# A change to a kernel

A Trainium2 kernel in raw Bass. Each change is traced through the code before it is run; then its result is given, and at the end why.

## The inputs

The reference program's inputs, by name, type and shape:

~~~text
x: float32 [6250, 256]
src: int32 [106250]
dst: int32 [106250]
L0_gnn_W1: float32 [256, 256]
L0_gnn_al1: float32 [2, 128]
L0_gnn_ar1: float32 [2, 128]
L0_gnn_b1: float32 [2, 128]
L0_gnn_W2: float32 [256, 256]
L0_gnn_al2: float32 [1, 256]
L0_gnn_ar2: float32 [1, 256]
L0_gnn_b2: float32 [1, 256]
L0_ffn_W_fx: float32 [256, 512]
L0_ffn_b_fx: float32 [512]
L0_ffn_W_x: float32 [256, 512]
L0_ffn_b_x: float32 [512]
L0_ffn_W_slice: float32 [64, 64]
L0_ffn_b_slice: float32 [64]
L0_ffn_W_q: float32 [64, 64]
L0_ffn_W_k: float32 [64, 64]
L0_ffn_W_v: float32 [64, 64]
L0_ffn_W_out: float32 [512, 256]
L0_ffn_b_out: float32 [256]
L0_ffn_temperature: float32 [1, 8, 1, 1]
L1_gnn_g0: float32 [256]
L1_gnn_b0: float32 [256]
L1_gnn_W1a: float32 [256, 256]
L1_gnn_b1a: float32 [256]
L1_gnn_g1: float32 [256]
L1_gnn_bt1: float32 [256]
L1_gnn_W1b: float32 [256, 256]
L1_gnn_b1b: float32 [256]
L1_gnn_W2a: float32 [256, 256]
L1_gnn_b2a: float32 [256]
L1_gnn_g2: float32 [256]
L1_gnn_bt2: float32 [256]
L1_gnn_W2b: float32 [256, 256]
L1_gnn_b2b: float32 [256]
L1_ffn_weight: float32 [256, 256]
L1_ffn_bias: float32 [256]
~~~

## The kernel

This version passes the check below. Parts that the changes do not touch are left out, as marked.

~~~python
import numpy as np
from contextlib import ExitStack
import concourse.bass as bass
from concourse import mybir
F32 = mybir.dt.float32
BF16 = mybir.dt.bfloat16
I32 = mybir.dt.int32
ALU = mybir.AluOpType
ACT = mybir.ActivationFunctionType
AX = mybir.AxisListType
N = 6250
D = 256
E = 106250
P = 128
# ... lines 15 to 21 left out
GS = 8
NG = -(-(-(-E // P) + NB) // GS)
RING = 4
TC = -(-NG * GS // P)
SK = TC * P
# ... lines 27 to 70 left out
class Core:
    def __init__(self, nc, stack):
# ... lines 73 to 96 left out
        self.psum = stack.enter_context(nc.psum_tensor("psum", [P, 4096], F32))
# ... lines 98 to 102 left out
    def bank(self, n, width=512):
        return self.psum[:, n * 512:n * 512 + width]
# ... lines 105 to 109 left out
    for before, after in zip(made, made[1:] + [None]):
# ... lines 111 to 133 left out
EARLY = 1
# ... lines 135 to 154 left out
def plan_steps(nc, core, src, dst, x, w1, al1, ar1, table):
# ... lines 156 to 179 left out
    tile_i, blk_off = scratch(TC, I32), scratch(TC)
# ... lines 181 to 185 left out
    with ExitStack() as st:
# ... lines 187 to 211 left out
        def _(dve):
# ... lines 213 to 217 left out
            nc.vector.tensor_scalar(place_key[0:NB, :], core.part[0:NB, :], float(NB - 1), float(1 << 20), ALU.is_ge, ALU.mult)
# ... lines 219 to 225 left out
            for b in range(1, NB + 1):
                ge(dve, less_summed, b - 4)
                nc.vector.tensor_scalar(less[b % 4][0:EP, :], blk[0:EP, :], float(b), None, ALU.is_lt).then_inc(less_set, 1)
            attention_columns(nc, core, dve, H1, gat1_weights(core), w_in)
            for q in range(EARLY):
# ... lines 231 to 239 left out
            dve.wait_ge(rooted, EARLY)
            nc.vector.reciprocal(core.moments[:, 0:EARLY * CH, 2:3], core.moments[:, 0:EARLY * CH, 1:2])
# ... lines 242 to 244 left out
        def _(act):
# ... lines 246 to 252 left out
            for q in range(EARLY):
# ... lines 254 to 264 left out
                last.then_inc(less_summed, 1)
            pe.wait_ge(counted, 1)
            pe.wait_ge(total_set, 1)
            nc.tensor.matmul(core.bank(0, 1)[0:NB, :], core.ident[:, 0:NB], total, start=True, stop=True)
            nc.tensor.matmul(core.bank(1, 1)[0:NB, :], core.ident[:, 64:64 + NB], total, start=True, stop=True)
            nc.tensor.matmul(core.bank(3, 1)[0:1, :], disorder[0:EP, :], core.ones[0:EP, 0:1], start=True, stop=True)
    with ExitStack() as st:
        keys_set, keys_wide, ranks_set, ranked, reached_set, brow_summed = sems(
            nc, st, "keys_set keys_wide ranks_set ranked reached_set brow_summed")
        block = st.enter_context(nc.Block())
        @block.vector
        def _(dve):
            nc.vector.tensor_copy(bound_i[0:NB, 0:1], core.bank(0, 1)[0:NB, :])
            nc.vector.tensor_copy(bound_i[0:NB, 1:2], core.bank(1, 1)[0:NB, :])
            nc.vector.tensor_scalar(core.unordered[:], core.bank(3, 1)[0:1, :], 1.0, None, ALU.min)
            dve.drain()
            nc.vector.tensor_single_scalar(tile_i[0:NB, 0:2], bound_i[0:NB, :], P.bit_length() - 1, ALU.arith_shift_right)
            dve.drain()
            nc.vector.tensor_copy(bound[0:NB, :], tile_i[0:NB, 0:2])
            nc.vector.tensor_copy(block_tile[0:NB, 0:1], core.part[0:NB, :])
            nc.vector.memset(shrink[0:NB, :], 0.0)
            dve.drain()
            nc.vector.scalar_tensor_tensor(size[0:NB, :], bound[0:NB, 1:2], 1.0, bound[0:NB, 0:1], ALU.add, ALU.subtract)
            nc.vector.tensor_copy(block_tile[0:NB, 1:2], bound[0:NB, 0:1])
            dve.drain()
            nc.vector.scalar_tensor_tensor(key[0:NB, :], size[0:NB, :], 64.0, place_key[0:NB, :], ALU.mult, ALU.add)
            nc.vector.tensor_scalar(shrink[0:NB, 1:2], size[0:NB, :], -1.0, None, ALU.mult)
            dve.drain()
            nc.vector.tensor_scalar(key_diag[0:NB, :], core.ident[0:NB, 0:NB], key[0:NB, 0:1], None, ALU.mult)\
                .then_inc(keys_set, 1)
            dve.wait_ge(keys_wide, 1)
            nc.vector.tensor_scalar(smaller[0:NB, :], core.bank(4, NB)[0:NB, :], key[0:NB, 0:1], 0.0, ALU.is_lt, ALU.add,
                                    accum_out=rank[0:NB, :])
            dve.drain()
            nc.vector.tensor_scalar(takes[0:NB, :], core.iota_col[0:NB, 0:NB], rank[0:NB, 0:1], None, ALU.is_equal)
            nc.vector.tensor_scalar(later[0:NB, :], core.iota_col[0:NB, 0:NB], rank[0:NB, 0:1], None, ALU.is_gt)
            nc.vector.tensor_scalar(takes_prev[0:NB, 1:NB], core.iota_col[0:NB, 0:NB - 1], rank[0:NB, 0:1], None, ALU.is_equal)
            nc.vector.memset(takes_prev[0:NB, 0:1], 0.0)
            dve.drain()
            nc.vector.tensor_tensor(smaller[0:NB, :], takes[0:NB, :], takes_prev[0:NB, :], ALU.subtract).then_inc(ranks_set, 1)
            dve.wait_ge(ranked, 1)
            nc.vector.tensor_copy(steps_by[0:NB, :], core.bank(5, 2)[0:NB, :])
            nc.vector.tensor_copy(first_step[0:NB, :], core.bank(6, 1)[0:NB, :])
            nc.vector.tensor_scalar(core.order_at[:, :, 0:1].rearrange("o b n -> o (b n)"), core.bank(7, NB)[0:1, :], float(OWN), None,
                                    ALU.mult)
            nc.vector.tensor_scalar(core.order_at[:, :, 1:2].rearrange("o b n -> o (b n)"), core.bank(7, NB)[0:1, :], float(ACW),
                                    float(AGG0), ALU.mult, ALU.add)
            dve.drain()
            nc.vector.tensor_scalar(block_wide[0:NB, :], core.ones[0:NB, :], steps_by[0:NB, 0:1], None, ALU.mult)
            nc.vector.tensor_scalar(reached[0:NB, :], k_idx[0:NB, :], first_step[0:NB, 0:1], None, ALU.is_ge)\
                .then_inc(reached_set, 1)
            dve.wait_ge(brow_summed, 1)
            nc.vector.tensor_copy(brow.rearrange("p (a k) -> p a k", a=2),
                                  core.psum[:, 512:512 + 2 * 512].rearrange("p (a k) -> p a k", a=2)[:, :, 0:SK // 2])
            nc.vector.tensor_tensor(trow[0:1].rearrange("p (a k) -> p a k", a=2), k_idx[0:1].rearrange("p (a k) -> p a k", a=2),
                                    core.psum[0:1, 4 * 512:6 * 512].rearrange("p (a k) -> p a k", a=2)[:, :, 0:SK // 2], ALU.add)
            dve.drain()
            nc.vector.tensor_tensor(core.step_same[:, 1:SK], brow[:, 1:SK], brow[:, 0:SK - 1], ALU.is_equal)
            nc.vector.memset(core.step_same[:, 0:1], 0.0)
            nc.vector.tensor_scalar(core.step_at[:], brow[0:1, :], float(ACW), float(AGG0), ALU.mult, ALU.add)
            nc.vector.tensor_scalar(core.step_sel[:], brow[0:NB, :], core.part[0:NB, 0:1], None, ALU.is_equal)
            dve.drain()
            nc.vector.tensor_scalar(core.step_reset[:], core.step_same[:], -1.0, FAR, ALU.add, ALU.mult)
        @block.tensor
        def _(pe):
            pe.wait_ge(keys_set, 1)
            nc.tensor.matmul(core.bank(4, NB)[0:NB, :], core.ones[0:NB, 0:NB], key_diag[0:NB, :], start=True, stop=True)\
                .then_inc(keys_wide, 1)
            pe.wait_ge(ranks_set, 1)
            nc.tensor.matmul(core.bank(5, 2)[0:NB, :], smaller[0:NB, :], block_tile[0:NB, :], start=True, stop=False)
            nc.tensor.matmul(core.bank(5, 2)[0:NB, :], takes_prev[0:NB, :], shrink[0:NB, :], start=False, stop=True)
            nc.tensor.matmul(core.bank(6, 1)[0:NB, :], later[0:NB, :], size[0:NB, :], start=True, stop=True)
            nc.tensor.matmul(core.bank(7, NB)[0:1, :], core.part[0:NB, 0:1], takes[0:NB, :], start=True, stop=True)\
                .then_inc(ranked, 1)
            pe.wait_ge(reached_set, 1)
            for a in range(2):
                half = reached[0:NB, a * (SK // 2):(a + 1) * (SK // 2)]
                nc.tensor.matmul(core.bank(1 + a, SK // 2), block_wide[0:NB, :], half, start=True, stop=True)
                last = nc.tensor.matmul(core.bank(4 + a, SK // 2)[0:1, :], steps_by[0:NB, 1:2], half, start=True, stop=True)
            last.then_inc(brow_summed, 1)
# ... lines 345 to 351 stand in the diff
        (turned, tiles_set, shifted, flipped, kept, moments_set, rooted, tile_set, tile_turned, tile_copied, product,
         row_set) = sems(nc, st, "turned tiles_set shifted flipped kept moments_set0 rooted0 g1_tile g1_tile_turned "
                                 "g1_tile_copied g1_product g1_row_set")
        stored = ring_sems(nc, st, "g1_stored", 4)
        rows_in = core.stack.enter_context(nc.semaphore("plan_rows_in"))
        block = st.enter_context(nc.Block())
        t_ps, b_ps = core.bank(0, TC), core.bank(1, TC)
        @block.tensor
        def _(pe):
            for c in range(TC):
                nc.tensor.matmul(t_ps[:, c:c + 1], trow[0:1, c * P:(c + 1) * P], core.ones[0:1, 0:1], start=True, stop=True)
                last = nc.tensor.matmul(b_ps[:, c:c + 1], brow[0:1, c * P:(c + 1) * P], core.ones[0:1, 0:1],
                                        start=True, stop=True)
            last.then_inc(turned, 1)
            for s in range(NB + 1):
                if s == FLIP_AT:
                    pe.wait_ge(shifted, 1)
                    for n, flip in enumerate((f_src, f_dst)):
                        for c in range(TC):
                            last = nc.tensor.transpose(core.psum[:, (2 + 2 * n) * 512 + c * P:(2 + 2 * n) * 512 + (c + 1) * P],
                                                       flip[:, c * P:(c + 1) * P], core.ident[:])
                    last.then_inc(flipped, 1)
                if s < NB:
                    pe.wait_ge(tile_set, s + 1)
                    ge(pe, tile_copied, s - 1)
                    for k in range(2):
                        last = nc.tensor.transpose(core.bank(s % 2)[:, k * P:(k + 1) * P],
                                                   xs[:, s * D + k * P:s * D + (k + 1) * P], core.ident[:])
                    last.then_inc(tile_turned, 1)
                if s >= 1:
                    b = s - 1
                    pe.wait_ge(tile_copied, b + 1)
                    ge(pe, row_set, b - 1)
                    for k in range(2):
                        last = nc.tensor.matmul(core.bank(6 + b % 2, D + 2 * H1), columns[:, b % 4, k], wk[:, k],
                                                start=(k == 0), stop=(k == 1))
                    last.then_inc(product, 1)
        @block.gpsimd
        def _(pool):
            pool.wait_ge(tiles_set, 1)
            pool.nop(nofuse=True)
            for c in range(TC):
                for got, part in ((g_src, src_rows), (g_dst, dst_rows)):
                    nc.gpsimd.indirect_dma_start(
                        got[:, c * P:(c + 1) * P], None, part,
                        bass.IndirectOffsetOnAxis(ap=tile_i[:, c:c + 1], axis=0)).then_inc(rows_in, 16)
# ... lines 398 to 407 stand in the diff
                    nc.vector.reciprocal(core.moments[:, q * CH:(q + 1) * CH, 2:3], core.moments[:, q * CH:(q + 1) * CH, 1:2])
                    dve.drain()
                for b in range(q * CH, (q + 1) * CH):
                    tile = xs[:, b * D:(b + 1) * D]
                    normalized(nc, core, tile, tile, b).then_inc(tile_set, 1)
                if q == CHAIN_AT - 1:
                    dve.wait_ge(rows_in, 32 * TC)
                    nc.vector.tensor_copy(f_src, g_src)
                    nc.vector.tensor_copy(f_dst, g_dst)
                    dve.drain()
                    for c in range(TC):
                        nc.vector.tensor_scalar(f_dst[:, c * P:(c + 1) * P], f_dst[:, c * P:(c + 1) * P],
                                                blk_off[:, c:c + 1], None, ALU.subtract)
                    dve.drain()
                    nc.vector.tensor_copy(b_dst, f_dst).then_inc(shifted, 1)
            dve.wait_ge(flipped, 1)
            nc.vector.tensor_copy(core.step_idx[:], core.psum[:, 2 * 512:2 * 512 + SK])
            nc.vector.tensor_copy(core.step_dst[:], core.psum[:, 4 * 512:4 * 512 + SK])
        @block.scalar
        def _(act):
            for s in range(NB + 2):
                if s < NB:
                    act.wait_ge(tile_turned, s + 1)
                    ge(act, product, s - 3)
                    nc.scalar.activation(columns[:, s % 4].rearrange("p c f -> p (c f)"), core.bank(s % 2, D), ACT.Copy)\
                        .then_inc(tile_copied, 1)
                if s >= 2:
                    b = s - 2
                    prod = core.bank(6 + b % 2, D + 2 * H1)
                    act.wait_ge(product, b + 1)
                    ge(act, stored[b % 4], b // 4 * 16)
                    nc.scalar.activation(rows[:, b % 4, 0:D + H1].rearrange("p (h c) -> p h c", h=H1)[:, :, 0:HD],
                                         prod[:, 0:D].rearrange("p (h c) -> p h c", h=H1), ACT.Copy)
                    nc.scalar.activation(rows[:, b % 4, D + H1:ROW1], prod[:, D:D + H1], ACT.Copy)
                    nc.scalar.activation(core.ends[:, :, b], prod[:, D:D + 2 * H1], ACT.Copy).then_inc(row_set, 1)
                if s in ROOT_AT:
                    q = ROOT_AT.index(s)
                    act.wait_ge(moments_set, q + 1)
                    chunk_root(nc, core, EARLY + q).then_inc(rooted, 1)
        @block.sync
        def _(sp):
            for b in range(NB):
                if b == FLIP_AT:
                    sp.wait_ge(shifted, 1)
                    sp.dma_start(core.dl_rows.rearrange("(c p) e -> p c e", p=P),
                                 b_dst.rearrange("p (c e) -> p c e", e=P)).then_inc(kept, 16)
                sp.wait_ge(row_set, b + 1)
                sp.dma_start(table[b * P:(b + 1) * P, :], rows[:, b % 4]).then_inc(stored[b % 4], 16)
            for r in range(4):
                sp.wait_ge(stored[r], 16 * ((NB + 3 - r) // 4))
            sp.wait_ge(kept, 16)
def bucket_edges(nc, core, src_rows, dst_rows, total):
    ROWS = -(-E // P)
    BU = NB + 1
    at = [0]
    def scratch(cols, dt=F32):
        view = core.work[:, at[0]:at[0] + cols]
        at[0] += cols
        return view if dt == F32 else view.bitcast(dt)
    rows_i = scratch(SK, I32), scratch(SK, I32)
    rows_f = scratch(SK), scratch(SK)
    edge = scratch(SK), scratch(SK)
    blk, blk_i = scratch(SK), scratch(SK, I32)
    earlier, free, firsts = scratch(P), scratch(BU), scratch(NB)
    hot, place, hit, spot = scratch(BU), scratch(BU), scratch(BU), scratch(1)
    spot_i, pay = scratch(1, I32), (scratch(1, I32), scratch(1, I32))
    assert at[0] <= RING * GS * ROW1
    with ExitStack() as st:
        rows_in, converted, turned, hot_set, ranked, spots_set = sems(
            nc, st, " ".join("bucket_" + n for n in "rows_in converted turned hot_set ranked spots_set".split()))
        placed = [core.stack.enter_context(nc.semaphore(f"edges_placed{n}")) for n in range(2)]
        block = st.enter_context(nc.Block())
        def flag(eng):
            return eng.value_load(core.unordered[0:1, 0:1])
        @block.sync
        def _(sp):
            with sp.If(flag(sp) > 0):
                for view, rows in zip(rows_i, (src_rows, dst_rows)):
                    for c in range(TC):
                        n = min(P, ET - c * P)
                        if c == TC - 1:
# ... lines 489 to 491 left out
        def _(dve):
# ... lines 493 to 509 left out
            with dve.If(flag(dve) > 0):
                for view in rows_i:
                    nc.vector.memset(view[:, (TC - 1) * P:], 0)
# ... lines 513 to 516 left out
                dve.wait_ge(rows_in, 32 * TC)
# ... lines 518 to 520 left out
                dve.wait_ge(turned, 1)
# ... lines 522 to 528 left out
                nc.vector.tensor_scalar(blk, blk_i, float(NB), None, ALU.min)
                nc.vector.tensor_copy(free[:, 0:NB], core.bank(1, NB))
                nc.vector.memset(free[:, NB:BU], float(E))
# ... lines 532 to 534 left out
        def _(pe):
# ... lines 536 to 539 left out
            with pe.If(flag(pe) > 0):
# ... lines 541 to 543 left out
                for n in range(2):
                    for c in range(TC):
# ... lines 546 to 548 left out
                last.then_inc(turned, 1)
# ... lines 550 to 563 left out
def dense_tiles(nc, name, core, weights, width, prepare, finish, store, func=ACT.Copy, side=None):
    lhs = core.work[:, 0:4 * D].rearrange("p (r c f) -> p r c f", r=4, c=2)
    turned = core.work[:, 4 * D:8 * D].rearrange("p (r c f) -> p r c f", r=4, c=2)
    SLOTS = NB + 3
    with ExitStack() as st:
# ... lines 569 to 592 left out
        def _(pe):
            def slot(s, c, t):
# ... lines 595 to 600 left out
                if in_range(s, 2, NB + 2):
# ... lines 602 to 604 left out
                    for k in range(2):
                        last = nc.tensor.matmul(core.bank(4 + r, width), turned[:, r, k], weights[k],
# ... lines 607 to 610 left out
        def _(act):
            def slot(s, c, t):
                act.wait_ge(tile_turned, s + 1)
                ge(act, product, s - 3)
                nc.scalar.activation(turned[:, c].rearrange("p c f -> p (c f)"), core.bank(c, D), func)\
# ... lines 616 to 679 left out
def spread_attention(nc, core, heads, w2=None, vecs2=None):
    sb = core.work
    turned = sb[0:NB, 0:heads * P].rearrange("b (h p) -> b h p", h=heads)
    small = sb[:, 1024:1024 + 256]
    with ExitStack() as st:
# ... lines 685 to 692 left out
        def _(dve):
# ... lines 694 to 700 left out
            for h in range(heads):
                last = nc.vector.tensor_copy(turned[:, h], core.bank(2, heads * P)[0:NB, h * P:(h + 1) * P])
# ... lines 703 to 721 left out
        def _(pe):
# ... lines 723 to 730 left out
            for h in range(heads):
                for a in range(2):
                    last = nc.tensor.matmul(core.bank(4 + 2 * h + a, SK // 2), turned[:, h],
                                            core.step_sel[:, a * (SK // 2):(a + 1) * (SK // 2)], start=True, stop=True)
                last.then_inc(er_spread, 1)
def edge_pass(nc, core, name, table, row, heads, attend):
# ... lines 737 to 760 left out
    TURNED = 3 - heads
    turned = core.psum[:, 0:TURNED * G4 * P].rearrange("p (r n) -> p r n", r=TURNED)
# ... lines 763 to 776 left out
    with ExitStack() as st:
# ... lines 778 to 784 left out
        rows_in = [core.stack.enter_context(nc.semaphore(f"{name}_rows_in{r}")) for r in range(RING)]
# ... lines 786 to 814 left out
        def _(dve):
# ... lines 816 to 824 left out
            def slot(s, c, t):
# ... lines 826 to 855 left out
                if mid:
                    for a in range(2):
                        dve.wait_ge(turned_done, 2 * (s - 1) + a + 1)
                        nc.vector.tensor_reduce(
                            top.rearrange("p j h -> p (j h)")[:, a * (G4 // 2):(a + 1) * (G4 // 2)],
                            turned[:, (c - 1) % TURNED].rearrange("p (a n e) -> p a n e", a=2, e=P)[:, a], AX.X, ALU.max).then_inc(top_read, 1)
# ... lines 862 to 945 left out
        def _(pe):
            def flip(g, c):
                for j in range(GS):
# ... lines 949 to 951 left out
                    for h in range(heads):
                        n = j * heads + h
                        last = nc.tensor.transpose(turned[:, c % TURNED, n * P:(n + 1) * P], masked[:, j, h], core.ident[:])
# ... lines 955 to 1062 left out
def weight_sums(nc, core, name, heads, inv, vec, bias, rows=None):
# ... lines 1064 to 1301 left out
def slice_attention(nc, core, total, w_fx, b_fx, w_q, w_k, w_v, w_out, v2):
# ... lines 1303 to 1327 left out
    with ExitStack() as st:
# ... lines 1329 to 1412 left out
        def _(act):
            act.wait_ge(shifted, 1)
            nc.scalar.activation(attn, attn, ACT.Exp, scale=float(DH) ** -0.5).then_inc(exp_set, 1)
# ... lines 1416 to 1536 left out
def gin_edges(nc, core, name, table, wa, ba, gamma, beta, wb, bb, norm=None):
# ... lines 1538 to 1558 left out
    with ExitStack() as st:
# ... lines 1560 to 1564 left out
        rows_in = [core.stack.enter_context(nc.semaphore(f"{name}_rows_in{r}")) for r in range(RGE)]
# ... lines 1566 to 1771 left out
def gin_layer(nc, core, name, table=None, x2_rows=None):
# ... lines 1773 to 1900 left out
        core = Core(nc, st)
# ... lines 1902 to 1943 left out
~~~

## The check

Each version is built for the chip and then run in the instruction-level simulator with its race detector on. The run must end, and the outputs must be finite and agree with the reference within bounds. A version can fail by a data race, a semaphore race, a deadlock, NaN or inf, wrong values, a read of memory that it has not written, or a refusal by the build. The simulator fills memory that was never written with NaN and refuses most reads of bytes that still belong to an earlier tile.

## Change 1, to the kernel above

~~~diff
--- before.py
+++ after.py
@@ -345,7 +345,7 @@
     bucket_edges(nc, core, src_rows, dst_rows, total)
     wk, rows = gat1_weights(core), gat1_rows(core)
     columns = core.work[:, 4 * D:8 * D].rearrange("p (r c f) -> p r c f", r=4, c=2)
-    FLIP_AT = 20
+    FLIP_AT = 22
     ROOT_AT = (4, 9, 14, 25, 30, 35)
     CHAIN_AT = 4
     with ExitStack() as st:
@@ -398,10 +398,11 @@
         @block.vector
         def _(dve):
             nc.vector.memset(rows, 1.0)
-            dve.wait_ge(turned, 1)
-            nc.vector.tensor_copy(tile_i[:, 0:TC], t_ps).then_inc(tiles_set, 1)
-            nc.vector.tensor_scalar(blk_off[:, 0:TC], b_ps, float(P), None, ALU.mult)
             for q in range(NB // CH):
+                if q == EARLY:
+                    dve.wait_ge(turned, 1)
+                    nc.vector.tensor_copy(tile_i[:, 0:TC], t_ps).then_inc(tiles_set, 1)
+                    nc.vector.tensor_scalar(blk_off[:, 0:TC], b_ps, float(P), None, ALU.mult)
                 if q >= EARLY:
                     chunk_stats(nc, core, dve, xs, q, moments_set)
                     dve.wait_ge(rooted, q - EARLY + 1)
~~~

### Trace

1. The hunks in order.
 - `FLIP_AT = 20` becomes 22: it places the `shifted` wait in the tensor and sync queues, and the transposes into banks 2 to 5.
 - On the vector queue, `dve.wait_ge(turned, 1)`, the copy of `t_ps` (bank 0) into `tile_i` with `tiles_set`, and the `blk_off` operation from `b_ps` (bank 1) move from before the `q` loop to the head of trip `q == EARLY`.

2. Sizes. N = 6250 gives NB = 49 tiles of 128. ceil(106250/128) = 831, plus 49 is 880, so NG = 110, TC = ceil(880/128) = 7 and SK = 896. `ROOT_AT` has six entries and EARLY = 1, which fits seven chunks with CH = 7. Chunk q covers tiles 7q to 7q+6.

3. Does FLIP_AT = 22 close a cycle? The tensor queue at s = 22 needs `shifted`, given in trip q = 3 (`CHAIN_AT - 1`) after `tile_set` reaches 28. Trips 1, 2 and 3 need `rooted` 1, 2 and 3. The scalar queue gives these at s = 4, 9 and 14, needing `tile_turned` 5, 10 and 15, all below 22. `rooted` 4 comes at s = 25 and needs `tile_turned` 26, which follows the flip; the flip needs only trip 3. No cycle appears.

4. Sync queue: b = 22 waits for `shifted`. While it waits, the scalar queue needs `stored[b % 4]` at `b // 4 * 16`. For row 21 that is `stored[1]` >= 80, from rows 1, 5, 9, 13 and 17, all issued before b = 22. For row 22 it is `stored[2]` >= 80, from rows 2 to 18. Neither blocks the tensor queue's arrival at s = 22, which needs tile 21 and product 20.

5. Flip destinations: n = 0 starts at column 1024 and n = 1 at 2048, each 896 wide, so banks 2-3 and 4-5. The tile transposes use banks 0-1 and the products banks 6-7. This place is undisturbed.

6. The gathers: gpsimd waits `tiles_set` 1, now given in trip 1. Their 14 transfers add 16 each, and `dve.wait_ge(rows_in, 32 * TC)` asks 224 in trip 3. The count holds, and trip 1 comes before trip 3.

7. Who may touch banks 0 and 1 between `turned` and the moved reads? The tensor queue writes seven columns into `t_ps` and seven into `b_ps`, increments `turned`, then enters s = 0. There it waits `tile_set` >= 1, and `ge(pe, tile_copied, -1)` asks for nothing in effect. It then transposes into `core.bank(0)[:, 0:256]`, which covers columns 0 to 6 of `t_ps`.

8. Before the change, `tile_set` 1 came from the vector queue after both reads of `t_ps` and `b_ps`, so that wait also protected the banks. After it, trip q = 0 skips the moved block, as q is not EARLY, and runs `normalized(...).then_inc(tile_set, 1)` for tiles 0 to 6. `tile_set` goes from 0 to 7 with neither bank read.

9. First tensor trips under the new order: s = 0 has `tile_set` 1 and overwrites bank 0. s = 1 needs `tile_set` 2 and `tile_copied` 0, and overwrites bank 1 columns 0 to 255. s = 2 returns to bank 0 once `tile_copied` is 1. The vector queue reaches q = 1 with only `wait_ge(turned, 1)`, which is already met before any of these transposes.

10. Could another wait order the transposes against the read? Between tile 0's `tile_set` and the copy, the printed vector lines hold no wait on `tile_turned`, `tile_copied` or `product`. The tensor queue waits on nothing that follows the copy either, since `tiles_set` is awaited by gpsimd alone. The transpose and the read are concurrent on every schedule as far as ordering goes. The scalar read `core.bank(s % 2, D)` likewise has no order with the vector read of the same bank. The Trainium skill's PSUM page says two engines on one bank and quadrant at once raise a collision, reads against reads included.

11. Later effect: if the transposes land first, `tile_i` holds converted feature values and the gathers would take wild row indices. That follows the unordered read and depends on timing.

12. `memset(rows, 1.0)` still precedes the first `tile_set`, so the scalar writes to `rows` stay behind it.

13. Weighing: the flip move closes. The moved reads lost the protection of `tile_set`, and the conflict of tensor writes to bank 0 with the vector read of `t_ps` is unordered on every schedule. It is met before bad indices can reach a gather. The forecast is a data race in banks 0 and 1.

Verdict before the run: it fails with a data race (chance of passing: 3 in 100).

### Result

The version failed with a data race.

~~~text
PsumBankConflict: PSUM bank conflict (core 0): DVE READ(psum) and the earlier PE WRITE(psum) both use PSUM bank 0, partitions 0-31, and nothing orders them: the earlier instruction is PE instruction #126 and engine DVE is only synchronized with PE instructions through #124.
Prior Instruction I-764 :  PE Matmult out=[dt.float32@psum_set+128:[[4096, 128], [1, 128]]] in=[dt.float32@ident_set:[[128, 128], [1, 128]], dt.float32@arena_set+13186:[[25700, 128], [1, 128]]] start_tensor_calc=True stop_tensor_calc=True is_transpose=True tile_size=(128, 128) tile_position=(0, 0)  update:S[g1_tile_turned]++1
Current Instruction I-1222 : DVE TensorCopy wait:S[turned]>=1 out=[dt.int32@arena_set+8788:[[25700, 128], [1, 7]]] in=[dt.float32@psum_set:[[4096, 128], [1, 7]]]  update:S[tiles_set]++1
~~~

## Trying a fix

Steps 7 to 10 found it. PE #126, I-764, is a `core.bank(s % 2)` transpose with k = 1, counted on `g1_tile_turned`; I-1222 is the DVE copy of `t_ps`, and `turned` covers PE only through #124. `b_ps` shares the fault in bank 1.

~~~diff
--- before.py
+++ after.py
@@ -356,5 +356,5 @@
         rows_in = core.stack.enter_context(nc.semaphore("plan_rows_in"))
         block = st.enter_context(nc.Block())
-        t_ps, b_ps = core.bank(0, TC), core.bank(1, TC)
+        t_ps, b_ps = core.bank(2, TC), core.bank(3, TC)
         @block.tensor
         def _(pe):
~~~

Banks 2 and 3 are written again only by the flips at s = 22, after `shifted`, which the vector queue gives in trip 3, behind both reads of trip 1. Tile transposes keep banks 0 and 1, products 6 and 7. No count or wait changes. The remaining risks are an unprinted earlier user of banks 2 or 3, likely closed off by its block's end, and a left-out overlap in the work area. A pass is likely. Chance of passing: 92 in 100.

The patched version passed the check.

The pass bears out the forecast; the patched version was not run on a chip. The patch cures the fault: the reads leave the banks of the tile transposes, and `shifted` keeps the flips behind them. It adds no wait and keeps both parts of the change, giving up only the free choice of banks 2 and 3 before the flip. The remark on an earlier user of those banks guessed at left-out lines; the run met no conflict there.

## Why change 1 failed

The rule comes from the PSUM page of the Trainium skill: two engines on one bank and quadrant must be ordered. Before the change, both reads stood ahead of the first `tile_set` on the vector queue, so the tensor queue's wait on it guarded the banks. A chip would be harmed: overlapping accesses collide, and a transpose that lands first replaces the columns meant for `tile_i`, leaving wrong gather indices (not run).

The trace in hindsight. The forecast was right. Steps 7 to 10 decided it: step 8 found that trip 0 raises `tile_set` "with neither bank read", and step 10 that no other wait orders the first transposes against the read. Step 10's "concurrent on every schedule" means unordered, as the message says. Recounted: 14 gathers times 16 is 224, and `stored[1]` for row 21 is 80. Steps 3 to 5 on `FLIP_AT` are supported by the patched version, which keeps 22. The bank 1 race of step 13 is not named by the message, and no run tested it alone, as `b_ps` moved together with `t_ps`. One clause of step 10 is false: the tensor queue does wait on something that follows the copy, since `pe.wait_ge(tile_set, s + 1)` at s = 7 asks for 8, which trip 1 gives after the copy, and `shifted` comes later still. Those waits come after the transposes of s = 0 to 6, so the forecast is unaffected.

To carry over. When an access to a PSUM bank is moved past a semaphore increment on its own engine, check whether another engine's wait on that increment was what kept its next access, read or write, out of the same bank and quadrant.
